# Initial carry of the destination spread in K before the last message-passing layer

A Trainium2 kernel in raw Bass, reviewed for correctness before it was run.

## The reference

~~~python
import numpy as np
import jax
import jax.numpy as jnp
def _softmax(x, axis=-1):
    return jax.nn.softmax(x, axis=axis)
def _gelu(x):
    return jax.nn.gelu(x, approximate=True)
def _silu(x):
    return jax.nn.silu(x)
def _sigmoid(x):
    return jax.nn.sigmoid(x)
def _layernorm(x, axis=-1, eps=1e-05):
    m = jnp.mean(x, axis=axis, keepdims=True)
    v = jnp.var(x, axis=axis, keepdims=True)
    return (x - m) / jnp.sqrt(v + eps)
def _scatter_add(tgt, idx, src, axis=0):
    return tgt.at[idx].add(src)
def _segment_sum(src, seg, n):
    return jax.ops.segment_sum(src, seg, n)
kernel_name = 'mk_gnn_preln_d4_gnn_r8_beb307'
def setup_inputs(seed: int=0):
    np.random.seed(seed)
    _w = jnp.asarray
    def _rec_inputs():
        import jax
        import jax.numpy as jnp
        _gk = jax.random.key(seed)
        x = -0.0001006 + 1 * jax.random.normal(jax.random.fold_in(_gk, 1), (12500, 48), jnp.float32)
        src = jax.random.randint(jax.random.fold_in(_gk, 2), (200000,), 0, 12500, jnp.int32)
        dst = jax.random.randint(jax.random.fold_in(_gk, 3), (200000,), 0, 12500, jnp.int32)
        _o = jnp.argsort(dst, stable=True)
        src = src[_o]
        dst = dst[_o]
        edge_attr_16 = 0.000196303 + 1.00016 * jax.random.normal(jax.random.fold_in(_gk, 12), (200000, 16), jnp.float32)
        edge_attr_32 = 0.000189758 + 1.00013 * jax.random.normal(jax.random.fold_in(_gk, 13), (200000, 32), jnp.float32)
        edge_weight1 = -0.000414295 + 0.999828 * jax.random.normal(jax.random.fold_in(_gk, 15), (200000, 1), jnp.float32)
        return (x, src, dst, edge_attr_16, edge_attr_32, edge_weight1)
    x, src, dst, edge_attr_16, edge_attr_32, edge_weight1 = _rec_inputs()
    def _L0_gnn_setup():
        import jax, jax.numpy as jnp
        import numpy as np
        N_NODES = 12500
        key = jax.random.key(seed)
        k1, k2, k3, k4, k5, k6 = jax.random.split(key, 6)
        node_dim, edge_dim, hidden = (48, 32, 128)
        E = 200000
        x = jax.random.normal(k1, (N_NODES, node_dim), dtype=jnp.float32)
        edge_index = jax.random.randint(k2, (2, E), 0, N_NODES, dtype=jnp.int64)
        edge_attr = jax.random.normal(k3, (E, edge_dim), dtype=jnp.float32)
        in_dim = 2 * node_dim + edge_dim
        s1 = 1.0 / np.sqrt(in_dim)
        s2 = 1.0 / np.sqrt(hidden)
        W1 = jax.random.uniform(k4, (in_dim, hidden), minval=-s1, maxval=s1, dtype=jnp.float32)
        b1 = jax.random.uniform(k5, (hidden,), minval=-s1, maxval=s1, dtype=jnp.float32)
        W2 = jax.random.uniform(k6, (hidden, node_dim), minval=-s2, maxval=s2, dtype=jnp.float32)
        b2 = jnp.zeros((node_dim,), dtype=jnp.float32)
        return {'x': x, 'edge_index': edge_index, 'edge_attr': edge_attr, 'W1': W1, 'b1': b1, 'W2': W2, 'b2': b2}
    _L0_gnn_all = _L0_gnn_setup()
    _L0_gnn_in = {k: v for k, v in _L0_gnn_all.items() if k in ('W1', 'b1', 'W2', 'b2')}
    del _L0_gnn_all
    def _L1_gnn_setup():
        import jax, jax.numpy as jnp
        import numpy as np
        N_NODES = 12500
        N_EDGES = 200000
        N_CLASSES = 48
        key = jax.random.key(seed)
        k1, k2, k3, k4 = jax.random.split(key, 4)
        soft_label = jax.random.normal(k1, (N_NODES, N_CLASSES), dtype=jnp.float32)
        e = jax.random.normal(k2, (N_EDGES, 1), dtype=jnp.float32)
        src = jax.random.randint(k3, (N_EDGES,), 0, N_NODES)
        dst = jax.random.randint(k4, (N_EDGES,), 0, N_NODES)
        return {'soft_label': soft_label, 'e': e, 'src': src, 'dst': dst}
    _L1_gnn_all = _L1_gnn_setup()
    _L1_gnn_in = {k: v for k, v in _L1_gnn_all.items() if k in ()}
    del _L1_gnn_all
    def _L2_gnn_setup():
        import jax, jax.numpy as jnp
        import numpy as np
        N_NODES = 12500
        N_EDGES = 200000
        IN_FEAT = 48
        OUT_FEAT = 48
        key = jax.random.key(seed)
        k_h, k_src, k_dst, k_tw, k_tb, k_pw, k_pb = jax.random.split(key, 7)
        lim = 1.0 / np.sqrt(IN_FEAT)
        return {'h': jax.random.normal(k_h, (N_NODES, IN_FEAT), dtype=jnp.float32), 'theta_w': jax.random.uniform(k_tw, (OUT_FEAT, IN_FEAT), jnp.float32, -lim, lim), 'theta_b': jax.random.uniform(k_tb, (OUT_FEAT,), jnp.float32, -lim, lim), 'phi_w': jax.random.uniform(k_pw, (OUT_FEAT, IN_FEAT), jnp.float32, -lim, lim), 'phi_b': jax.random.uniform(k_pb, (OUT_FEAT,), jnp.float32, -lim, lim), 'src': jax.random.randint(k_src, (N_EDGES,), 0, N_NODES, dtype=jnp.int64), 'dst': jax.random.randint(k_dst, (N_EDGES,), 0, N_NODES, dtype=jnp.int64)}
    _L2_gnn_all = _L2_gnn_setup()
    _L2_gnn_in = {k: v for k, v in _L2_gnn_all.items() if k in ('theta_w', 'theta_b', 'phi_w', 'phi_b')}
    del _L2_gnn_all
    def _L3_gnn_setup():
        import jax, jax.numpy as jnp
        import numpy as np
        N_NODES = 12500
        N_EDGES = 200000
        N_FEAT = 48
        N_EDGE_FEAT = 16
        HIDDEN = 128
        key = jax.random.key(seed)
        ks = jax.random.split(key, 8)
        tot = 2 * N_FEAT + N_EDGE_FEAT
        s1 = 1.0 / np.sqrt(tot)
        s2 = 1.0 / np.sqrt(HIDDEN)
        return {'x': jax.random.normal(ks[0], (N_NODES, N_FEAT), dtype=jnp.float32), 'edge_index': jax.random.randint(ks[1], (2, N_EDGES), 0, N_NODES, dtype=jnp.int64), 'edge_feat': jax.random.normal(ks[2], (N_EDGES, N_EDGE_FEAT), dtype=jnp.float32), 'W1': jax.random.normal(ks[3], (tot, HIDDEN), dtype=jnp.float32) * s1, 'b1': jnp.zeros((HIDDEN,), dtype=jnp.float32), 'W2': jax.random.normal(ks[4], (HIDDEN, HIDDEN), dtype=jnp.float32) * s2, 'b2': jnp.zeros((HIDDEN,), dtype=jnp.float32), 'W3': jax.random.normal(ks[5], (HIDDEN, N_FEAT), dtype=jnp.float32) * s2, 'b3': jnp.zeros((N_FEAT,), dtype=jnp.float32)}
    _L3_gnn_all = _L3_gnn_setup()
    _L3_gnn_in = {k: v for k, v in _L3_gnn_all.items() if k in ('W1', 'b1', 'W2', 'b2', 'W3', 'b3')}
    del _L3_gnn_all
    return {'x': x, 'src': src, 'dst': dst, 'edge_attr_16': edge_attr_16, 'edge_attr_32': edge_attr_32, 'edge_weight1': edge_weight1, 'L0_gnn_W1': _L0_gnn_in['W1'], 'L0_gnn_b1': _L0_gnn_in['b1'], 'L0_gnn_W2': _L0_gnn_in['W2'], 'L0_gnn_b2': _L0_gnn_in['b2'], 'L2_gnn_theta_w': _L2_gnn_in['theta_w'], 'L2_gnn_theta_b': _L2_gnn_in['theta_b'], 'L2_gnn_phi_w': _L2_gnn_in['phi_w'], 'L2_gnn_phi_b': _L2_gnn_in['phi_b'], 'L3_gnn_W1': _L3_gnn_in['W1'], 'L3_gnn_b1': _L3_gnn_in['b1'], 'L3_gnn_W2': _L3_gnn_in['W2'], 'L3_gnn_b2': _L3_gnn_in['b2'], 'L3_gnn_W3': _L3_gnn_in['W3'], 'L3_gnn_b3': _L3_gnn_in['b3']}
def reference(x, src, dst, edge_attr_16, edge_attr_32, edge_weight1, L0_gnn_W1, L0_gnn_b1, L0_gnn_W2, L0_gnn_b2, L2_gnn_theta_w, L2_gnn_theta_b, L2_gnn_phi_w, L2_gnn_phi_b, L3_gnn_W1, L3_gnn_b1, L3_gnn_W2, L3_gnn_b2, L3_gnn_W3, L3_gnn_b3):
    import jax
    import jax.numpy as jnp
    def _L0_gnn_ref(x, edge_index, edge_attr, W1, b1, W2, b2):
        import jax, jax.numpy as jnp
        import numpy as np
        N_NODES = 12500
        src, dst = (edge_index[0], edge_index[1])
        x_i = x[dst]
        x_j = x[src]
        tmp = jnp.concatenate([x_i, x_j, edge_attr], axis=1)
        h = jax.nn.relu(tmp @ W1 + b1)
        msg = h @ W2 + b2
        out = jax.ops.segment_sum(msg, dst, num_segments=N_NODES)
        return out
    def _L1_gnn_ref(soft_label, e, src, dst):
        import jax, jax.numpy as jnp
        import numpy as np
        N_NODES = 12500
        N_EDGES = 200000
        N_CLASSES = 48
        N = soft_label.shape[0]
        logits = e[:, 0]
        seg_max = jax.ops.segment_max(logits, dst, num_segments=N)
        seg_max = jnp.where(jnp.isfinite(seg_max), seg_max, 0.0)
        ex = jnp.exp(logits - seg_max[dst])
        seg_sum = jax.ops.segment_sum(ex, dst, num_segments=N)
        a = ex / seg_sum[dst]
        msg = soft_label[src] * a[:, None]
        rst = jax.ops.segment_sum(msg, dst, num_segments=N)
        return jax.nn.elu(rst)
    def _L2_gnn_ref(h, theta_w, theta_b, phi_w, phi_b, src, dst):
        import jax, jax.numpy as jnp
        import numpy as np
        N_NODES = 12500
        N_EDGES = 200000
        IN_FEAT = 48
        OUT_FEAT = 48
        phi_all = h @ phi_w.T + phi_b
        diff = h[dst] - h[src]
        e = diff @ theta_w.T + theta_b + phi_all[src]
        out = jax.ops.segment_max(e, dst, num_segments=N_NODES)
        out = jnp.where(jnp.isneginf(out), 0.0, out)
        return out
    def _L3_gnn_ref(x, edge_index, edge_feat, W1, b1, W2, b2, W3, b3):
        import jax, jax.numpy as jnp
        import numpy as np
        N_NODES = 12500
        N_EDGES = 200000
        N_FEAT = 48
        N_EDGE_FEAT = 16
        HIDDEN = 128
        source = edge_index[0]
        target = edge_index[1]
        edge = jnp.concatenate([x[source], x[target], edge_feat], axis=-1)
        h = jax.nn.relu(edge @ W1 + b1)
        h = jax.nn.relu(h @ W2 + b2)
        message = h @ W3 + b3
        n = x.shape[0]
        msum = jax.ops.segment_sum(message, target, num_segments=n)
        cnt = jax.ops.segment_sum(jnp.ones((target.shape[0],), dtype=x.dtype), target, num_segments=n)
        update = msum / jnp.maximum(cnt, 1.0)[:, None]
        return x + update
    edge_index = jnp.stack([src, dst])
    h = jnp.maximum(_layernorm(x, axis=-1), 0.0)
    x = x + _L0_gnn_ref(h, edge_index, edge_attr_32, L0_gnn_W1, L0_gnn_b1, L0_gnn_W2, L0_gnn_b2)
    h = jnp.maximum(_layernorm(x, axis=-1), 0.0)
    x = x + _L1_gnn_ref(h, edge_weight1, src, dst)
    h = jnp.maximum(_layernorm(x, axis=-1), 0.0)
    x = x + _L2_gnn_ref(h, L2_gnn_theta_w, L2_gnn_theta_b, L2_gnn_phi_w, L2_gnn_phi_b, src, dst)
    h = jnp.maximum(_layernorm(x, axis=-1), 0.0)
    x = x + _L3_gnn_ref(h, edge_index, edge_attr_16, L3_gnn_W1, L3_gnn_b1, L3_gnn_W2, L3_gnn_b2, L3_gnn_W3, L3_gnn_b3)
    return x
_drawn_inputs = setup_inputs
def setup_inputs(seed=0):
    import zlib
    import numpy as np
    out = dict(_drawn_inputs(seed))
    spreads = {'L0_gnn_b2': (0.0, 0.1),
     'L3_gnn_b1': (0.0, 0.8),
     'L3_gnn_b2': (0.0, 0.646),
     'L3_gnn_b3': (0.0, 0.343)}
    factors = {'edge_attr_16': 5.512, 'L2_gnn_theta_b': 2.689}
    for name, (base, spread) in spreads.items():
        noise = np.random.default_rng([zlib.crc32(name.encode()), seed]).standard_normal(out[name].shape)
        drawn = base * np.exp(spread * noise) if base else spread * noise
        out[name] = jnp.asarray(drawn.astype(out[name].dtype))
    for name, factor in factors.items():
        out[name] = (out[name] * factor).astype(out[name].dtype)
    return out
~~~

## The kernel before

This version failed with a data race:

~~~text
RaceCondition: Single-core race (core 0)
WRITE(K) without proper synchronization with prior op WRITE(K) which is DVE instruction #5018, but this WRITE is only synchronized with DVE instructions through #5017. The current op is SDMA packets on HWDGE queue of SP (qSPDynamicHW) engines 0,1,2,3,4,5,6,7,8,9,10,11,12,13,14,15 (#2093 on engine 0).
Prior Instruction I-75394 : DVE Memset wait:S[picks_summed2]>=194 out=[dt.float32@K_set+4095:[[4096, 128], [1, 1]]] mode=Const constant=0  update:S[vector_done]++1
Current Instruction I-3804 :  SP DMACopy out=[dt.float32@K_set+199680:[[4096, 16], [1, 1024]]] in=[dt.float32@in_ea3_dram_set+3072:[[200704, 16], [1, 1024]]] queue=qSPDynamicHW mode=Copy oob_is_err=True cce_op=AluOpType.bypass single_packet=False ant_dge_precooked=True  update:S[ea_in3]+=16
Prior Instruction Traceback:
  File 
~~~

Parts that the change does not touch are left out, as marked.

~~~python
import concourse.bass as bass
from concourse import mybir
from contextlib import ExitStack
P = 128
D = 48
TJ = 4
CHUNK = P * TJ
CH = 4
GROUP = CH * CHUNK
RING = 2 * CH
NODE_BLOCKS = 7
SEARCH_BLOCK = 256
SEARCH_STEP = 9
SEARCH_RING = 11
SEARCH_OWN = 8
WIDE = 64
QUAD = 32
QUADS = P // QUAD
PICK_SPAN = 10
PICK_SLOTS = (1, 2, 3, 5, 6, 7)
PICK_COLUMN = TJ - 1
PICK_RING = 4
EDGE_PICK_SLOTS = (7,)
EDGE_PICK_CYCLE = RING // len(EDGE_PICK_SLOTS)
EDGE_PICK_FIRST = 2 * RING
SCATTER_AT = 6
ROUND = 1.5 * 2.0 ** 23
BIG = 3.0e38
# ... lines 29 to 47 left out
def build(nc, x_in, src_in, dst_in, dst_prev_in, ea0_in, ea3_in, bound_in, w_in,
# ... lines 49 to 52 left out
    ALU = mybir.AluOpType
    ACT = mybir.ActivationFunctionType
    AX = mybir.AxisListType.X
    N = x_in.shape[0]
    B = N // P
    E = dst_in.shape[0]
    EC = E // P
    BOUNDS = E // SEARCH_BLOCK
    STEPS = (B + 1) // SEARCH_STEP
    ZEROS = EC // 16
    GROUPS = E // GROUP
    TURNS = GROUPS // 2
    NCH = src_in.shape[1]
    STREAM = NCH * CHUNK // QUADS
    DUOS = -(-NCH // 2)
    HALVES = GROUPS
    NQ = B // NODE_BLOCKS
    HID = L0_W1.shape[1]
    PICKS = stream_picks(NCH)
    NP = len(PICKS)
    EDGE_PICKS = edge_picks(NCH)
    NP_ALL = NP + len(EDGE_PICKS)
    SPAN = PICK_SPAN
    PICK_GROUPS = -(-B // SPAN)
    ZERO_STEP = next(k for k in (7, 6, 5, 3, 2, 1) if EC // 16 % k == 0)
# ... lines 78 to 87 left out
    dram = lambda name, shape, dt: nc.dram_tensor(name, shape, dt, kind="Internal").ap()
# ... lines 89 to 100 left out
    with ctx:
        place_of = {}
        def sb(name, shape, dt=f32):
            place_of[name] = -(-nc.sbuf_base // 32) * 32
            return ctx.enter_context(nc.sbuf_tensor(name, shape, dt))
# ... lines 106 to 111 left out
        def sem(name):
            return ctx.enter_context(nc.semaphore(name))
# ... lines 114 to 178 left out
        G = sb("G", [P, RING, TJ, 112])
        G4 = G[:, :, :, :].rearrange("p a b c -> p (a b c)")[:, 0:RING * TJ * WIDE]\
            .rearrange("p (a j w) -> p a j w", j=TJ, w=WIDE)
        K = sb("K", [P, RING, CHUNK])
# ... lines 183 to 187 left out
        S = sb("S", [P, 4, CHUNK])
        S_duo = S[:, :, :].rearrange("p (a i) n -> p a (i n)", a=2)
        O = sb("O", [P, RING, TJ * WIDE])
# ... lines 191 to 193 left out
        R = sb("R", [P, 2, NODE_BLOCKS, WIDE])
# ... lines 195 to 201 left out
        pT_duo = ctx.enter_context(nc.psum_tensor("pT", [P, 2, CHUNK], f32))
        pT = [pT_duo[:, i, :] for i in range(2)]
        pEven = ctx.enter_context(nc.psum_tensor("pEven", [P, 2, CHUNK], f32))
        pOdd = ctx.enter_context(nc.psum_tensor("pOdd", [P, 2, CHUNK], f32))
        pRows = ctx.enter_context(nc.psum_tensor("pRows", [P, 2, CHUNK], f32))
# ... lines 207 to 212 left out
        PAIRED = ((0, 4), (4, NODE_BLOCKS))
# ... lines 214 to 270 left out
        PAIRS = RING // 2
        def per_pair(name):
            return [sem(f"{name}{i}") for i in range(PAIRS)]
        MLP = (0, 3)
        STREAMED = (1, 2)
# ... lines 276 to 303 left out
        KROWS = {0: 128, 3: 112}
        FIRST_DUO = {1: 0, 2: 2}
# ... lines 306 to 332 left out
        ALL_WEIGHTS = 16 * len(weight_loads)
# ... lines 334 to 568 left out
        def _(act):
# ... lines 570 to 643 left out
            for l in range(4):
# ... lines 645 to 677 left out
                def copy_rows(c, l=l):
# ... lines 679 to 681 left out
                    W = TJ * widths[l]
# ... lines 683 to 833 left out
        def _(dve):
# ... lines 835 to 908 left out
                                          ALU.mult, ALU.add))
            end, start = ends[:, 1:B + 1], ends[:, 0:B]
            link(dve.tensor_tensor(count[:, :], end, start, ALU.subtract))
            link(dve.tensor_scalar(filled[:, :], count[:, :], 0.0, None, ALU.is_gt))
            link(dve.tensor_scalar(node_id[:, :], node_id[:, :], float(E), None, ALU.add))
            link(dve.tensor_tensor(node_tmp[:, :], start, node_id[:, 1:B + 1], ALU.subtract))
            link(dve.tensor_tensor(node_tmp[:, :], node_tmp[:, :], filled[:, :], ALU.mult))
            dve.tensor_tensor(first_edge[:, :], node_tmp[:, :], node_id[:, 1:B + 1], ALU.add).then_inc(places_made, 1)
            dve.wait_ge(places_made, 1)
            link(dve.tensor_scalar(node_id[:, 0:B], end, -1.0, 0.0, ALU.add, ALU.max))
            link(dve.tensor_scalar(node_id[:, 0:B], node_id[:, 0:B], float(NCH * CHUNK - 1), None, ALU.min))
            dve.tensor_copy(last_edge[:, :], node_id[:, 0:B]).then_inc(places_made, 1)
            dve.wait_ge(places_made, 2)
            link(dve.tensor_scalar(node_tmp[:, :], node_id[:, 0:B], float(STREAM), None, ALU.is_ge))
            for a in range(2, QUADS):
                link(dve.tensor_scalar(ends[:, 0:B], node_id[:, 0:B], float(a * STREAM), None, ALU.is_ge))
                link(dve.tensor_tensor(node_tmp[:, :], node_tmp[:, :], ends[:, 0:B], ALU.add))
            link(dve.scalar_tensor_tensor(node_id[:, 0:B], node_tmp[:, :], -float(STREAM), node_id[:, 0:B],
                                          ALU.mult, ALU.add))
            link(dve.tensor_copy(node_id_i[:, 0:B], node_id[:, 0:B]))
            link(dve.tensor_scalar(node_tmp[:, :], node_tmp[:, :], float(QUAD * TJ), None, ALU.mult))
            for op, n, scale in ((ALU.arith_shift_right, (QUAD * TJ).bit_length() - 1, float(CHUNK - TJ)),
                                 (ALU.arith_shift_right, QUAD.bit_length() - 1, 1.0),
                                 (ALU.bitwise_and, QUAD - 1, float(TJ))):
                link(dve.tensor_scalar(block_idx[:, 0:B], node_id_i[:, 0:B], n, None, op))
                link(dve.tensor_copy(ends[:, 0:B], block_idx[:, 0:B]))
                link(dve.scalar_tensor_tensor(node_tmp[:, :], ends[:, 0:B], scale, node_tmp[:, :], ALU.mult, ALU.add))
            link(dve.tensor_copy(last_row[:, :], node_tmp[:, :]))
            dve.wait_ge(ident_done, 1)
            dve.tensor_copy(ident_h[:, :], ident[:, :]).then_inc(ident_done, 1)
            link(dve.tensor_tensor(seed[:, 0:1], ident[:, 49:50], ident[:, 82:83], ALU.add))
            link(dve.tensor_tensor(seed[:, 0:1], seed[:, 0:1], ident[:, 115:116], ALU.add))
            link(dve.tensor_scalar(seed[:, 1:2], seed[:, 0:1], BIG, -BIG, ALU.mult, ALU.add))
            link(dve.tensor_tensor(seed[:, 1:2], seed[:, 1:2], seed[:, 0:1], ALU.add))
            link(dve.tensor_scalar(node_tmp[:, :], count[:, :], 1.0, None, ALU.max))
            link(dve.reciprocal(inv_count[:, :], node_tmp[:, :]))
            link(dve.tensor_copy(pick_id[:, :], pick_id_i[:, :]))
            dve.wait_ge(pick_in, 32)
            link(dve.tensor_copy(pick_x[:, :, :], pick_i[:, :, :]))
            def divided(out, data, by):
                link(dve.tensor_scalar(out, data, 1.0 / by, 0.5 / by - 0.5, ALU.mult, ALU.add))
                link(dve.tensor_scalar(out, out, ROUND, None, ALU.add))
                link(dve.tensor_scalar(out, out, -ROUND, None, ALU.add))
            divided(pick_s[:, :, :], pick_x[:, :, :], B)
            link(dve.scalar_tensor_tensor(pick_x[:, :, :], pick_s[:, :, :], -float(B), pick_x[:, :, :], ALU.mult, ALU.add))
            divided(pick_t[:, :, :], pick_x[:, :, :], SPAN)
            dve.scalar_tensor_tensor(pick_s[:, 0, :], pick_s[:, 0, :], float(PICK_GROUPS), pick_t[:, 0, :],
                                     ALU.mult, ALU.add).then_inc(pick_made, 1)
            link(dve.scalar_tensor_tensor(pick_x[:, 1, :], pick_t[:, 1, :], -float(SPAN), pick_x[:, 1, :],
                                          ALU.mult, ALU.add))
            dve.wait_ge(same_stored, 32)
            def part_of(i, op, out):
                n = i.stop - i.start
                return dve.tensor_tensor(
                    out, pick_x[:, 1, i].rearrange("p (i o) -> p i o", o=1).to_broadcast([P, n, SPAN]),
                    pick_id[:, 0:SPAN].rearrange("p (o s) -> p o s", o=1).to_broadcast([P, n, SPAN]), op)
            link(part_of(slice(NP, NP_ALL), ALU.is_equal, edge_part))
            link(part_of(slice(0, NP), ALU.not_equal, unchosen))
            link(dve.tensor_scalar(unchosen, unchosen, -BIG, None, ALU.mult))
            link(dve.tensor_copy(span_id, pick_id[:, SPAN:SPAN + PICK_GROUPS]))
            dve.wait_ge(w_edge_in, 16)
            link(dve.tensor_scalar(e_tmp[:, :], e_start[:, :], -BIG, None, ALU.mult))
            link(dve.tensor_tensor_scan(e_max[:, :], e_tmp[:, :], e_w[:, :], -BIG, ALU.add, ALU.max))
            link(dve.tensor_copy(row_stat[:, 1:2], e_max[:, EC - 1:EC]))
            dve.tensor_reduce(row_stat[:, 0:1], e_tmp[:, :], AX, ALU.min).then_inc(carry_made, 1)
            link(dve.memset(carry_scan[:, 0:1], -BIG))
            dve.wait_ge(carry_hopped, 32)
            dve.tensor_tensor_scan(carry_scan[:, 1:P + 1], carry_row[:, 0, :], carry_row[:, 1, :], -BIG,
                                   ALU.add, ALU.max).then_inc(carry_made, 1)
            dve.wait_ge(carry_hopped, 64)
            link(dve.tensor_tensor_scan(e_max[:, :], e_tmp[:, :], e_w[:, :], carry[:, :], ALU.add, ALU.max))
            dve.tensor_tensor(e_tmp[:, :], e_w[:, :], e_max[:, :], ALU.subtract).then_inc(ex_arg_made, 1)
            dve.wait_ge(ex_made, 1)
            link(dve.tensor_tensor(e_w[:, 1:EC], e_max[:, 0:EC - 1], e_max[:, 1:EC], ALU.subtract))
            link(dve.tensor_tensor(e_w[:, 0:1], carry[:, :], e_max[:, 0:1], ALU.subtract))
            dve.tensor_scalar(e_w[:, :], e_w[:, :], 0.0, None, ALU.min).then_inc(ex_arg_made, 1)
            dve.wait_ge(ex_made, 2)
            link(dve.tensor_scalar(e_start[:, :], e_start[:, :], -1.0, 1.0, ALU.mult, ALU.add))
            dve.tensor_tensor(e_max[:, :], e_max[:, :], e_start[:, :], ALU.mult).then_inc(decay_made, 1)
            dve.wait_ge(weights_in, ALL_WEIGHTS)
            dve.tensor_tensor(wq[:, :, 0, :], phi2[:, :, :], wq[:, :, 1, :], ALU.subtract).then_inc(wq_made, 1)
            link(dve.tensor_tensor(tb[:, :, :], tb[:, :, :], pb[:, :, :], ALU.add))
            for l in range(4):
                def mask_of(c, rows):
                    k = c.slot % 2
                    return mask_h[rows, c.pair, k * CHUNK:(k + 1) * CHUNK]
                def spread_dst(c, l=l):
                    if c.at_pair_start:
                        dve.wait_ge(mask_in[c.pair], ((0 if l == 0 else TURNS) + c.turn + 1) * 16)
                    dve.wait_ge(transposed[l], c.n + 1)
                    if not (c.fixed and c.n == 0):
                        dve.wait_ge(dst_spread[l], c.n)
                    if not (c.fixed and c.n < RING):
                        dve.wait_ge(hidden1[l], c.n - (RING - 1))
                    r = slice(64, 64 + D)
                    dve.tensor_tensor_scan(K[r, c.slot, :], mask_of(c, r), pT[c.slot % 2][r, :],
                                           K[r, (c.slot - 1) % RING, CHUNK - 1:CHUNK], ALU.mult, ALU.add)\
                       .then_inc(dst_spread[l], 1)
                def choose_edge_pick(c, l=l):
                    if c.n + RING + 1 not in EDGE_PICKS:
                        return
                    i = EDGE_PICKS.index(c.n + RING + 1)
                    dve.wait_ge(edges_summed, i + 1)
                    dve.tensor_tensor(edge_chosen, edge_sum[:, 0:SPAN * D].rearrange("p (b d) -> p b d", d=D),
                                      edge_part[:, i, :].rearrange("p (b o) -> p b o", o=1)
                                      .to_broadcast([P, SPAN, D]), ALU.mult)
                def place_edge_pick(c, l=l):
                    if c.n + RING not in EDGE_PICKS:
                        return
                    dve.wait_ge(scanned[l], c.n - 2)
                    dve.tensor_reduce(G[:, c.slot, PICK_COLUMN, 0:D], edge_chosen.rearrange("p b d -> p d b"), AX, ALU.add)
                def mark_edge_pick(c, l=l):
                    if c.n + RING + EDGE_PICK_CYCLE not in EDGE_PICKS:
                        return
                    i = EDGE_PICKS.index(c.n + RING + EDGE_PICK_CYCLE)
                    dve.wait_ge(edge_row_in[i % 2], (i // 2 + 1) * 16)
                    row = mask_f[:, 2 * (i % 2), CHUNK:CHUNK + P]
                    dve.tensor_tensor(edge_onehot, row.rearrange("p (o n) -> p o n", o=1).to_broadcast([P, PICK_GROUPS, P]),
                                      span_id.rearrange("p (g o) -> p g o", o=1).to_broadcast([P, PICK_GROUPS, P]),
                                      ALU.is_equal).then_inc(edges_marked, 1)
                def scan(c, l=l):
                    dve.wait_ge((relu1 if l == 0 else relu2)[l], c.n + 1)
                    if not (c.fixed and c.n == 0):
                        dve.wait_ge(scanned[l], c.n)
                    if not (c.fixed and c.n < 4):
                        dve.wait_ge(rows_made[l], c.n - 3)
                    data = (pH1 if l == 0 else pH2)[c.slot % 2][:, :]
                    dve.tensor_tensor_scan(S[:, c.slot % 4, :], mask_of(c, slice(0, P)), data,
                                           S[:, (c.slot - 1) % 4, CHUNK - 1:CHUNK], ALU.mult, ALU.add)\
                       .then_inc(scanned[l], 1)
                W4 = TJ * WIDE
                def by_half(v, i):
                    return v.rearrange("q (f n j e) -> q f n j e", n=2, j=TJ, e=QUAD)[:, :, i, :, :]
                def by_row(v):
                    return v.rearrange("q (j b f) -> q b j f", j=TJ, f=QUAD)
                def mark_picks(d, l=l):
                    if d >= DUOS:
                        return
                    turn = (DUOS // PICK_RING if l == 2 else 0) + d // PICK_RING
                    if l == 2 and d % PICK_RING < FIRST_DUO[2]:
                        turn -= 1
                    dve.wait_ge(pick_row_in[d % PICK_RING], (turn + 1) * 16)
                    k = len(picks_of(d))
                    row = mask_f[:, d % PICK_RING, CHUNK:CHUNK + k * P].rearrange("p (k o n) -> p k o n", k=k, o=1)
                    dve.tensor_tensor(onehot[:, d % 2 * 2:d % 2 * 2 + k, :, :],
                                      row.to_broadcast([P, k, PICK_GROUPS, P]),
                                      span_id.rearrange("p (k g o) -> p k g o", k=1, o=1)
                                      .to_broadcast([P, k, PICK_GROUPS, P]), ALU.is_equal).then_inc(picks_marked[l], 1)
                def place_picks(d, l=l):
                    if d >= DUOS:
                        return
                    dve.wait_ge(picks_summed[l], d + 1 - FIRST_DUO[l])
                    picks = picks_of(d)
                    k, slot = len(picks), PICKS[picks[0]] % RING
                    last = dve.tensor_reduce(G4[:, slot:slot + k, PICK_COLUMN, 0:D],
                                             pick_sum[d % 2][:, 0:k, 0:SPAN * D]
                                             .rearrange("p k (b d) -> p k d b", d=D), AX, ALU.max)
                    if l == 1:
                        last.then_inc(picks_placed[l], 1)
                def place_next(d):
                    place_picks(d + 2)
                def mark_next(d):
                    mark_picks(d + 4)
                def turn_in(d, l=l):
                    if l == 1:
                        dve.wait_ge(weighted[l], d + 1)
                    else:
                        for n in chunks_of(d):
                            dve.wait_ge(gathered[n % RING], gathered_by(l, Chunk(0, n)))
                    for i in range(len(chunks_of(d))):
                        last = dve.transpose(by_half(pT[d % 2][:, :], i),
                                             by_row(G4[:, (2 * d + i) % RING, :, :].rearrange("p j w -> p (j w)")))
                    if d == 0:
                        link(last)
                def scan_streams(d, l=l):
                    half = d // 2
                    if d % 2 == 0:
                        dve.wait_ge(stream_mask_in[half % 2], ((l - 1) * TURNS + half // 2 + 1) * 16)
                    cols = 2 * QUAD * TJ
                    mask = (mask_f if l == 1 else mask_h)[:, 2 * (half % 2), d % 2 * cols:(d % 2 + 1) * cols]
                    op0, op1 = (ALU.add, ALU.max) if l == 2 else (ALU.mult, ALU.add)
                    for fb in range(2):
                        at = slice(fb * cols, (fb + 1) * cols)
                        last = dve.tensor_tensor_scan(S_duo[:, d % 2, at], mask, pT[d % 2][:, at],
                                                      S_duo[:, (d - 1) % 2, at.stop - 1:at.stop], op0, op1)
                    last.then_inc(scanned[l], 1)
                def turn_out(d, l=l):
                    dve.wait_ge(scanned[l], d + 1)
                    if d % 2 == 0 and d >= 4:
                        dve.wait_ge(half_stored[d // 2 % 2], ((l - 1) * TURNS + d // 4) * 16)
                    for i in range(len(chunks_of(d))):
                        last = dve.transpose(by_row(O[:, (2 * d + i) % RING, 0:W4]), by_half(S_duo[:, d % 2, 0:CHUNK], i))
                    if d % 2 == 1:
                        last.then_inc(turned_out[l], 1)
                if l == 1:
                    for d in range(2):
                        place_picks(d)
                        mark_picks(d + 2)
                if l == 3:
                    dve.wait_ge(picks_summed[2], DUOS - FIRST_DUO[2])
                    link(dve.memset(K[:, RING - 1, CHUNK - 1:CHUNK], 0.0))
                if l == 2:
                    dve.wait_ge(picks_summed[1], DUOS)
                    dve.wait_ge(hq_made, 2 * NQ)
                    for d in range(FIRST_DUO[2], PICK_RING):
                        mark_picks(d)
                    dve.wait_ge(hq_copied, 4 * NQ)
                    link(dve.tensor_copy(h_high[:, :, :], hq[:, :, :]))
                    dve.wait_ge(hq_stored, 16 * NQ)
                    dve.tensor_tensor(h_low[:, :, :], hq[:, :, :], h_high[:, :, :].bitcast(f32), ALU.subtract)\
                       .then_inc(split_made[2], 1)
                if l in STREAMED:
                    link(dve.memset(S_duo[:, 1, 2 * P - 1:2 * P], 0.0 if l == 1 else -BIG))
                    link(dve.tensor_copy(S_duo[:, 1, 4 * P - 1:4 * P], seed[:, l - 1:l]))
                stages = {0: [(0, choose_edge_pick), (0, spread_dst), (0, place_edge_pick), (0, mark_edge_pick), (2, scan)],
                          1: [(2, turn_out), (0, turn_in), (0, place_next), (1, scan_streams), (0, mark_next)],
                          2: [(2, turn_out), (0, turn_in), (0, place_next), (1, scan_streams), (0, mark_next)],
                          3: [(0, spread_dst), (2, scan)]}[l]
                if l in MLP:
                    by_chunks(stages, NCH)
                else:
                    in_steps(stages, DUOS)
                if l == 0:
                    dve.wait_ge(transposed[0], NCH)
                    dve.wait_ge(hidden1[0], NCH)
                    dve.wait_ge(pick_stored, 16)
                    link(dve.tensor_copy(span_id, pick_id[:, SPAN:SPAN + PICK_GROUPS]))
                    for d in range(2):
                        mark_picks(d, 1)
                    dve.memset(G4.rearrange("p a j w -> p (a j w)"), 0.0).then_inc(G4_zeroed, 1)
                    dve.wait_ge(ex_in, 16 * QUADS)
                    dve.transpose(ex[:, :, :].rearrange("p n j -> p (n j)"), e_w[:, :]).then_inc(ex_turned, 1)
                if l in STREAMED:
                    dve.wait_ge(tails_in, 16 * (QUADS - 1) * l)
                    link(dve.tensor_copy(carried[:, 0, :], tail[:, 0, :]))
                    for a in range(1, QUADS - 1):
                        at = tail[:, a, D + a:D + a + 1]
                        if l == 2:
                            link(dve.tensor_scalar(tail_gap[:, a - 1:a], at, -1.0, BIG, ALU.add, ALU.mult))
                            at = tail_gap[:, a - 1:a]
                        op0, op1 = (ALU.add, ALU.max) if l == 2 else (ALU.mult, ALU.add)
                        link(dve.scalar_tensor_tensor(carried[:, a, :], carried[:, a - 1, :], at, tail[:, a, :], op0, op1))
                def join_streams(q, W, l=l):
                    s = q % 2
                    reach = R[:, s, :, D + 1:D + QUADS]
                    if l == 2:
                        link(dve.tensor_scalar(behind[:, s, :, :], reach, -1.0, BIG, ALU.add, ALU.mult))
                        reach = behind[:, s, :, :]
                    for a in range(QUADS - 1):
                        link(dve.tensor_tensor(
                            before[:, :, 0:W], reach[:, :, a:a + 1].to_broadcast([P, NODE_BLOCKS, W]),
                            carried[:, a, 0:W].rearrange("p (o w) -> p o w", o=1).to_broadcast([P, NODE_BLOCKS, W]),
                            ALU.add if l == 2 else ALU.mult))
                        link(dve.tensor_tensor(R[:, s, :, 0:W], R[:, s, :, 0:W], before[:, :, 0:W],
                                               ALU.max if l == 2 else ALU.add))
                v = l + 1
                for q in range(NQ + 1):
                    if v < 4 and q and (v != 2 or q == NQ):
                        finish_norm(v, q - 1)
                    if q == NQ:
                        break
                    s = q % 2
                    bs = slice(q * NODE_BLOCKS, (q + 1) * NODE_BLOCKS)
                    rows = R[:, s, :, 0:D]
                    dve.wait_ge(last_rows_in[v][s], (q // 2 + 1) * 16 * NODE_BLOCKS)
                    if v == 1:
                        link(dve.tensor_tensor(u[:, s, :, :], rows, over_features(filled[:, bs]), ALU.mult))
                        link(dve.tensor_tensor(x[:, bs, :], x[:, bs, :], u[:, s, :, :], ALU.add))
                        link(dve.tensor_tensor(u2[:, s, :, :], over_features(count[:, bs]),
                                               b2_0[:, :, :].to_broadcast([P, NODE_BLOCKS, D]), ALU.mult))
                        dve.tensor_tensor(x[:, bs, :], x[:, bs, :], u2[:, s, :, :], ALU.add)\
                           .then_inc(last_rows_used[v], 1)
                        dve.wait_ge(last_rows_used[v], q + 1)
                    elif v == 2:
                        join_streams(q, D + 1)
                        link(dve.reciprocal(ns[:, s, 5, :], R[:, s, :, D]))
                        link(dve.tensor_tensor(ns[:, s, 5, :], ns[:, s, 5, :], filled[:, bs], ALU.mult))
                        link(dve.tensor_tensor(u[:, s, :, :], rows, over_features(ns[:, s, 5, :]), ALU.mult))
                        dve.tensor_scalar(u2[:, s, :, :], u[:, s, :, :], 0.0, None, ALU.min).then_inc(elu_arg, 1)
                        if q:
                            finish_norm(v, q - 1)
                        dve.wait_ge(elu_exp, q + 1)
                        link(dve.scalar_tensor_tensor(u[:, s, :, :], u[:, s, :, :], 0.0, u2[:, s, :, :],
                                                      ALU.max, ALU.add))
                        dve.scalar_tensor_tensor(x[:, bs, :], u[:, s, :, :], -1.0, x[:, bs, :], ALU.add, ALU.add)\
                           .then_inc(last_rows_used[v], 1)
                        dve.wait_ge(last_rows_used[v], q + 1)
                    elif v == 3:
                        join_streams(q, D)
                        link(dve.tensor_tensor(u[:, s, :, :], rows, h[:, bs, 0:D], ALU.add))
                        link(dve.tensor_tensor(u[:, s, :, :], u[:, s, :, :],
                                               tb[:, :, :].to_broadcast([P, NODE_BLOCKS, D]), ALU.add))
                        link(dve.tensor_tensor(u[:, s, :, :], u[:, s, :, :], over_features(filled[:, bs]), ALU.mult))
                        dve.tensor_tensor(x[:, bs, :], x[:, bs, :], u[:, s, :, :], ALU.add)\
                           .then_inc(last_rows_used[v], 1)
                        dve.wait_ge(last_rows_used[v], q + 1)
                    else:
                        link(dve.tensor_tensor(u[:, s, :, :], rows, over_features(inv_count[:, bs]), ALU.mult))
                        link(dve.tensor_tensor(u[:, s, :, :], u[:, s, :, :],
                                               b3_3[:, :, :].to_broadcast([P, NODE_BLOCKS, D]), ALU.add))
                        dve.tensor_tensor(u[:, s, :, :], u[:, s, :, :], over_features(filled[:, bs]), ALU.mult)\
                           .then_inc(last_rows_used[v], 1)
                        dve.wait_ge(last_rows_used[v], q + 1)
                        link(dve.tensor_tensor(u[:, s, :, :], u[:, s, :, :], h[:, bs, 0:D], ALU.add))
                        dve.tensor_tensor(x[:, bs, :], x[:, bs, :], u[:, s, :, :], ALU.add).then_inc(out_made, 1)
                    if v < 4:
                        layernorm(v, q)
def kernel(**inputs):
    import numpy as np
    import concourse.bacc as _bacc
    from concourse import mybir as _mybir
    from concourse.bass_utils import run_bass_kernel_spmd as _run
    x = np.asarray(inputs["x"])
    n_nodes = x.shape[0]
    blocks = -(-n_nodes // (P * NODE_BLOCKS)) * NODE_BLOCKS
    N = P * blocks
    assert N > n_nodes
    edges = np.asarray(inputs["src"]).shape[0]
    E = -(-edges // (2 * GROUP)) * 2 * GROUP
    def padded(a, fill):
        a = np.asarray(a)
        return np.concatenate([a, np.full((E - edges,) + a.shape[1:], fill, a.dtype)])
    src = padded(inputs["src"], 0)
    dst = padded(inputs["dst"], n_nodes)
    chunks = -(-edges // CHUNK)
    src4 = src[:chunks * CHUNK].reshape(QUADS, -1, TJ, QUAD).transpose(0, 3, 1, 2).reshape(P, -1, TJ)
    src4 = np.concatenate([src4, np.zeros((P, E // CHUNK - chunks, TJ), src.dtype)], 1)
    picks = src4[:, stream_picks(chunks), PICK_COLUMN]
    edge_picks_of = src[:chunks * CHUNK].reshape(-1, P, TJ)[edge_picks(chunks), :, PICK_COLUMN].T
    picks = np.concatenate([picks, edge_picks_of], 1)
    arrays = {
        "x": np.concatenate([x, np.zeros((N - n_nodes, D), x.dtype)]),
        "src": np.ascontiguousarray(src[:chunks * CHUNK].reshape(-1, P, TJ).transpose(1, 0, 2)),
        "dst": dst,
        "dst_prev": np.concatenate([np.full((1,), -1, dst.dtype), dst[:-1]]),
        "ea0": np.ascontiguousarray(padded(inputs["edge_attr_32"], 0).T),
        "ea3": np.ascontiguousarray(padded(inputs["edge_attr_16"], 0).T),
        "bound": dst[SEARCH_BLOCK - 1::SEARCH_BLOCK],
        "w": padded(inputs["edge_weight1"], 0)[:, 0],
        "src4": src4, "pick_rows": picks.T.reshape(-1), "pick_cols": picks,
        "L0_W1": inputs["L0_gnn_W1"], "L0_b1": inputs["L0_gnn_b1"],
        "L0_W2": inputs["L0_gnn_W2"], "L0_b2": inputs["L0_gnn_b2"],
        "thetaT": np.asarray(inputs["L2_gnn_theta_w"]).T, "phiT": np.asarray(inputs["L2_gnn_phi_w"]).T,
        "theta_b": inputs["L2_gnn_theta_b"], "phi_b": inputs["L2_gnn_phi_b"],
        "L3_W1": inputs["L3_gnn_W1"], "L3_b1": inputs["L3_gnn_b1"],
        "L3_W2": inputs["L3_gnn_W2"], "L3_b2": inputs["L3_gnn_b2"],
        "L3_W3": inputs["L3_gnn_W3"], "L3_b3": inputs["L3_gnn_b3"],
    }
    nc = _bacc.Bacc("TRN2", target_bir_lowering=False, num_devices=1)
    given, args = {}, []
    for name, a in arrays.items():
        a = np.ascontiguousarray(a)
        given[f"in_{name}_dram"] = a
        args.append(nc.dram_tensor(f"in_{name}_dram", a.shape, _mybir.dt.from_np(a.dtype), kind="ExternalInput").ap())
    args.append(nc.dram_tensor("out_dram", (N, D), _mybir.dt.float32, kind="ExternalOutput").ap())
    build(nc, *args)
    r = _run(nc, [given], core_ids=[0])
    return r.results[0]["out_dram"][:n_nodes]
~~~

## The change

Before layer 3 the Vector engine clears the one column of `K` that the first `spread_dst` scan reads as its starting state. The change clears that column only on the partitions that hold destination features, 64 to 111, which are the ones the scan uses. The edge-attribute rows of `K`, which a DMA from the SP queue fills on its own schedule, are no longer touched. The reported unordered pair of writes should then no longer overlap, with no extra semaphore needed.

~~~diff
--- before.py
+++ after.py
@@ -1105,9 +1105,9 @@
                         place_picks(d)
                         mark_picks(d + 2)
                 if l == 3:
                     dve.wait_ge(picks_summed[2], DUOS - FIRST_DUO[2])
-                    link(dve.memset(K[:, RING - 1, CHUNK - 1:CHUNK], 0.0))
+                    link(dve.memset(K[64:64 + D, RING - 1, CHUNK - 1:CHUNK], 0.0))
                 if l == 2:
                     dve.wait_ge(picks_summed[1], DUOS)
                     dve.wait_ge(hq_made, 2 * NQ)
                     for d in range(FIRST_DUO[2], PICK_RING):
~~~

## The check

The check is the build for the chip, then a run in the instruction-level simulator with its race detector on. The run must end, and the outputs must be finite and agree with the reference within bounds. The ways it can end:

A. it passes
B. a data race: two accesses to the same memory (SBUF, PSUM or DRAM) that nothing orders, a PSUM bank conflict among them
C. a semaphore race: a wait that different increments can meet, or an increment or clear that is not ordered with a wait and can change what the wait sees
D. deadlock or hang: instructions wait on each other for ever, whether the build finds the cycle, the simulator stops, or the run times out
E. NaN or inf turns up in an output or on the way
F. wrong values: finite, but they differ from the reference by more than the check allows
G. a read of memory that was never written or still holds another tile's data, or an access out of bounds
H. the build refuses the kernel: no space, an operand or instruction that the hardware rules do not allow, or a check of the builder such as low-precision accumulation
I. the chip stops the program with an error

## The review, before the run

**The reported pair.** A `K` row is `RING * CHUNK` = 8 · 512 = 4096 elements. The DMA's offset 199680 is 48 · 4096 + 3072, so it writes partitions 48–63, elements 3072–4095, which are slots 6 and 7. The old memset wrote element 4095 on all 128 partitions, so the two met on 16 words. The new memset covers partitions 64–111 (`64:64 + D`, D = 48). The intersection with 48–63 is empty, so no ordering between SP and this memset is needed.

**Is the smaller area enough?** The only reader of the carry is `spread_dst`, through `K[r, (c.slot - 1) % RING, CHUNK - 1:CHUNK]` with `r = slice(64, 64 + D)`. At chunk 0 that is slot 7, element 511, partitions 64–111, which is exactly what is cleared. Partitions 0–63 of slot 7 need no seed. Rows 48–63 come from the ea3 DMA, and rows 0–47 should come from the copy of the transposed source features. `KROWS` gives 112 for layer 3, so rows 112–127 should not be read there.

**Order against earlier users.** The column appears to be shared with pick buffers during layers 1 and 2. `dve.wait_ge(picks_summed[2], DUOS - FIRST_DUO[2])` remains. NCH = 391 gives DUOS = 196, so the wait is for 194, as the message shows. `place_picks` already waits up to 195 + 1 − 2 = 194 at its last duo, so this value is reachable. The old memset wrote a superset and was itself recorded without a complaint, so the smaller write adds no conflict with anything earlier.

**Order against later users.**
- The first scan follows `link(...)`, which increments `vector_done` according to the message. This looks like the self-wait used throughout for dependent Vector instructions. It matters because chunk 0 skips the `dst_spread` wait.
- Chunk 7 overwrites slot 7 after `dst_spread[l] >= 7`, on the same engine.
- The tensor engine should read slot 7 only after chunk 7's spread increments `dst_spread`, which comes after the memset.
- A copy of source rows into partitions 0–47 used to overlap the memset too, and no longer does.

**The DMA against older writes.** With the memset gone from rows 48–63, the older Vector writes there precede instruction 5017, through which the DMA is already ordered. Vector has by then waited for `picks_summed[2]`, so pick matmuls reading shared memory are covered transitively. The ea3 loads for pairs 0 to 2 target slots 0–5 and should have been issued earlier without a report.

**Build rules.** A Vector access starting at partition 64 over 48 partitions is already used by `spread_dst`. The dtype is fp32 in SBUF and the step is one row. The memset has no inputs, so the quadrant rules for two-input instructions do not apply.

**Counts.** Instruction order, increments and waits are unchanged. Layer 3 mask waits are `(TURNS + turn + 1) * 16` with TURNS = 49, consistent with one full earlier pass of 49 loads per pair.

**Numerics.** The carry is 0.0 on every lane, and `dst_prev` starts at −1, so the first mask should be 0 as well. The `S` carry of layer 3 is slot 3, element 511. The streamed layers write `S_duo[:, i, 0:512]`, which is slots 0 and 2, so slot 3 keeps a finite layer 0 value and is multiplied by the zero mask.

**Least trusted place.** The rest of layer 3 after this point: the failed run stopped near its start, so its gathers, ring reuse, message reduction and final values are not vouched for by that run. Values from layers 0–2, including the picked rows, had not been compared with the reference either. The visible code shows no fault there, but the SP, ACT and PE programs are mostly left out.

Chances: A 78%, B 8%, C 2%, D 2%, E 2%, F 5%, G 1%, H 1%, I 1%.

Forecast: A.

## The result

The version passed the check. It also gave the right result on a Trainium2 chip.

## Why

**The pair that raced no longer overlaps.** A row of `K` is `RING * CHUNK` = 8 · 512 = 4096 elements. The DMA's offset 199680 is 48 · 4096 + 3072, so it writes partitions 48–63, elements 3072–4095, which are slots 6 and 7. The old memset wrote element 4095 on all 128 partitions and so met the DMA on 16 words. The new `K[64:64 + D, RING - 1, CHUNK - 1:CHUNK]` covers partitions 64–111. The two areas are disjoint, so nothing has to order them.

The two runs decide this. The changed slice is the only difference between them: the first ended with the race report, the second passed.

**Older Vector writes to the DMA's rows.** The report says the DMA was synchronised with Vector instructions through #5017, and the memset was #5018. Every earlier Vector write was therefore already ordered before the DMA. The memset lay just beyond that point, and moving it off partitions 48–63 was enough. No wait was added.

**The cleared area is still large enough.** In layer 3 `spread_dst` uses `r = slice(64, 64 + D)`, and its carry is `K[r, (c.slot - 1) % RING, CHUNK - 1:CHUNK]`. At chunk 0 that is slot 7, element 511, partitions 64–111, exactly what is cleared. In the Vector program as printed this expression is the only read of that column as a carry.

**The memset comes before the first scan.** Chunk 0 skips the `dst_spread` wait through `if not (c.fixed and c.n == 0)`. Unless another wait in `spread_dst` covers it, the order of the two Vector instructions therefore rests on `link(...)` around the memset. The body of `link` is left out; the report shows that the memset increments `vector_done`.

**Counts are untouched.** NCH = 391 gives DUOS = 196, so `dve.wait_ge(picks_summed[2], DUOS - FIRST_DUO[2])` waits for 194. `place_picks` at duo 195 already waits for 195 + 1 − 2 = 194 in layer 2. The change adds and removes no increment or wait.

**Small slips that would have hurt (not run).** `K[0:64 + D, ...]` would still meet the DMA's rows. A slice ending before 112 would leave the top lanes of the carry with whatever layers 0 to 2 left in that column. Dropping `link` would leave the memset and the scan's read of it with no semaphore between them, unless a wait in `spread_dst` happened to cover it.

**What the evidence does not settle.** `dst_prev` starts with −1, which suggests that the first mask value is 0. The old carry would then be multiplied by zero. No run without the memset is shown. Which other buffers, if any, share the bytes of `K` in layers 1 and 2 is in lines left out. The waits of the SP, ACT and PE programs in layer 3 are also left out; for those, the passing run is the only evidence.

## On a chip

The version also gave the right result on a Trainium2 chip, so the main question is answered for that run. The Trainium skill's page "VectorE: DVE Perf Modes" reports stale reads on trn2 between two consecutive Vector instructions with no semaphore. Here `link(...)` stands between memset and first scan, though its body is among the lines left out.

## The review in hindsight

The forecast was right. The deciding step was turning the DMA's flat offset into partitions and slots: "so it writes partitions 48–63, elements 3072–4095, which are slots 6 and 7", and then finding the intersection with 64–111 empty. The matching half was checking the only reader, "exactly what is cleared", so that the smaller memset did not trade a race for an unseeded carry.

Using the report's "through #5017" to cover the older Vector writes was also sound.

One step was thinner than it reads: "Vector has by then waited for `picks_summed[2]`". The wait for 194 printed in the report belongs to the memset itself, #5018, which lies beyond what the DMA was ordered with. As far as the wait goes, the step holds because `place_picks` at duo 195 makes the same wait earlier, in layer 2; where `picks_summed[2]` is incremented is left out. The review quoted that wait, but only to show that 194 can be reached.

## What to carry to other kernels

When a race report gives flat offsets, divide by the row length to get partitions and columns for both accesses before choosing between a new wait and a smaller write. If the overlap lies in rows that no reader of the write needs, narrowing the write removes that overlap without adding a wait. Then check that the narrowed area still covers every element its readers take, and that what is left of the write is ordered with every other access to it. Read the number after "synchronized with DVE instructions through" as well: it tells which earlier instructions of that one engine are already ordered before the reported access; other engines and later instructions have to be checked apart.
